# A change to a kernel

A Trainium2 kernel in raw Bass. Each change is traced through the code before it is run; then its result is given, and at the end why.

## The inputs

From the reference program:

~~~python
kernel_name = 'mk_metaformer_d1_conv_nchw384_r4_fc019b'
~~~

The reference program's inputs, by name, type and shape:

~~~text
x: float32 [1, 96, 48, 48]
L0_conv_w_qkv: float32 [288, 96]
L0_conv_b_qkv: float32 [288]
L0_conv_w_dw: float32 [288, 1, 3, 3]
L0_conv_b_dw: float32 [288]
L0_conv_w_proj: float32 [96, 96]
L0_conv_b_proj: float32 [96]
L0_conv_temperature: float32 [8, 1, 1]
L0_conv_a1: float32 [1]
L0_conv_a2: float32 [1]
L0_conv_a3: float32 [1]
L0_conv_a4: float32 [1]
L0_ffn_gate_w: float32 [96, 4]
L0_ffn_gate_b: float32 [4]
L0_ffn_w1: float32 [4, 96, 384]
L0_ffn_b1: float32 [4, 384]
L0_ffn_w2: float32 [4, 384, 96]
L0_ffn_b2: float32 [4, 96]
~~~

## The kernel

This version passes the check below. Parts that the changes do not touch are left out, as marked.

~~~python
import concourse.bass as bass
from concourse import mybir
from contextlib import ExitStack
F32 = mybir.dt.float32
F32R = mybir.dt.float32r
BF16 = mybir.dt.bfloat16
I32 = mybir.dt.int32
ALU = mybir.AluOpType
ACT = mybir.ActivationFunctionType
AX = mybir.AxisListType
C = 96
IMG = 48
TOK = IMG * IMG
# ... lines 14 to 22 left out
NH = E * HT
CH = 384
NCH = TOK // CH
TPC = CH // 128
NT = TOK // 128
# ... lines 28 to 36 stand in the diff
GO_PARTS = ((0, 0, 3), (0, 3, 9), (1, 9, 18))
BY_VECTOR_2 = (0, 1, 2, 3, 4, 5, 6, 7, 13, 14, 15, 16, 17)
BY_SCALAR_2 = (8, 9, 10, 11, 12)
SCALAR_TILES = {1: (8, 9), 2: (10, 11, 12)}
TURNS_IN_FIRST = ((), (), (), (1,), (2,), (3, 4))
WHOLE = {0: (0, 1, 2, 3, 4), 1: (1, 2), NCH - 1: (4, 5)}
# ... lines 43 to 48 left out
HB = 3
BANK = 512
# ... lines 51 to 54 left out
P_GATE = P_PROJ + C
P_DW = P_GATE + E
P_SPLIT = P_DW + 27
P_BDW = P_SPLIT
P_PW = P_BDW + 3
P_BPROJ = P_PW + C
P_TEMP = P_BPROJ + 1
P_A = P_TEMP + 1
P_B2 = P_A + 4
P_END = P_B2 + E
K_ID = 0
K_BLK = K_ID + 128
# ... lines 67 to 82 stand in the diff
    return tuple(e for e in range(E) if (HT * e + HT - 1) // 2 == q)
def gated_now(c, p):
    if is_chunk(c, 0):
        return ()
    if is_chunk(c, 1):
        return SECOND_CHUNK.get(p, ())
    if p < LAG:
        return tuple((c - 1, e) for e in finished(p - LAG + NPAIR))
    return tuple((c, e) for e in finished(p - LAG))
def is_kept(c, e):
    return isinstance(c, int) and c * E + e < KEPT
def is_whole(c, p):
    return isinstance(c, int) and p in WHOLE.get(c, ())
# ... lines 96 to 112 left out
def build(nc, x, xt, par, b1, w1, w2, const, sel, gbias, out):
    ctx = ExitStack()
    with ctx:
        def sb(name, shape, dt=F32):
            return ctx.enter_context(nc.sbuf_tensor(name, shape, dt))
        def sem(name):
            return ctx.enter_context(nc.semaphore(name))
        psum = ctx.enter_context(nc.psum_tensor("psum", [128, 8 * BANK], F32))
        def bank(b, rows=C, cols=BANK, at=0):
            return psum[0:rows, b * BANK + at:b * BANK + at + cols]
        xs = sb("xs", [C, TOK])
        pars = sb("pars", [C + 1, P_END])
        cst = sb("cst", [128, K_END])
        ident = cst[:, K_ID:K_ID + 128]
        ident_b = sb("ident_b", [128, 128], BF16)
# ... lines 128 to 130 left out
        wx = sb("wx", [C + 1, XW])
# ... lines 132 to 134 left out
        w2s = sb("w2s", [128, NH * C])
        w2_hi = sb("w2_hi", [128, NH * C], F32R)
        w2_lo = sb("w2_lo", [128, NH * C], F32R)
        xT = sb("xT", [128, NT * C])
        xnT = sb("xnT", [128, NT * C])
        stats = sb("stats", [128, NT * 6])
        mv = sb("mv", [128, NT * 2])
# ... lines 142 to 146 left out
        xn_hi = sb("xn_hi", [C + 1, TOK], F32R)
        xn_lo = sb("xn_lo", [C + 1, TOK], F32R)
        var = sb("var", [128, NT])
        seed = sb("seed", [128, NT])
        nhalf = sb("nhalf", [128, NT])
        newton = sb("newton", [128, NT])
        newton2 = sb("newton2", [128, NT])
        nmr = sb("nmr", [128, NT])
        pooled = sb("pooled", [C, 3 * PAD * PAD])
# ... lines 156 to 163 stand in the diff
        kp_lo = sb("kp_lo", [C, PAD * PAD], F32R)
        idle_b = sb("idle_b", [128, BANK], BF16)
        sqj = sb("sqj", [C, PIX])
        qpart = sb("qpart", [C, PIX])
        ssq = sb("ssq", [C, 4])
# ... lines 169 to 188 left out
        go = sb("go", [C + 1, TOK])
        pr = sb("pr", [C, PIX])
        gs = sb("gs", [128, NT * E])
        gm = sb("gm", [128, NT])
        ge = sb("ge", [128, NT * E])
        gsum = sb("gsum", [128, NT])
        grest = sb("grest", [128, NT * E])
        gcmp = sb("gcmp", [128, NT * E * E])
        grank = sb("grank", [128, NT * E])
        gate = sb("gate", [128, NT * E])
        gparts = sb("gparts", [128, NT * 3 * E], BF16)
        gateT = sb("gateT", [128, TOK], BF16)
        gb = sb("gb", [C, E * CH])
        hf = sb("hf", [128, 2 * 2 * CH])
        h_hi = sb("h_hi", [128, HB * 2 * CH], F32R)
        h_whole = sb("h_whole", [128, HB * 2 * CH])
        h_lo = sb("h_lo", [128, HB * 2 * CH], F32R)
        y0 = sb("y0", [C, KEPT * CH])
        yg = sb("yg", [C, E * CH])
        x_in = sem("x_in")
        xt_in = [sem(f"xt_in{i}") for i in range(3)]
        sel_in, gbias_in = sem("sel_in"), sem("gbias_in")
# ... lines 211 to 217 stand in the diff
        diag_set, qd_set = sem("diag_set"), sem("qd_set")
        qp_split = sem("qp_split")
        sel_set = sem("sel_set")
        w_split = sem("w_split")
        w_high = sem("w_high")
# ... lines 223 to 228 stand in the diff
        kconv_done, k_ready = sem("kconv_done"), sem("k_ready")
        qmm_done, qconv_done = sem("qmm_done"), sem("qconv_done")
        vtap_done, v_ready, qtap_done = sem("vtap_done"), sem("v_ready"), sem("qtap_done")
        ssq_done, knorm_done, khat_ready = sem("ssq_done"), sem("knorm_done"), sem("khat_ready")
        qkT_done, qkT_copied = sem("qkT_done"), sem("qkT_copied")
        score_done = sem("score_done")
        nmax_done, exp_done = sem("nmax_done"), sem("exp_done")
        att_ready, attT_done, attT_copied = sem("att_ready"), sem("attT_done"), sem("attT_copied")
        av_done, gelu_o, proj_done, proj_ready = sem("av_done"), sem("gelu_o"), sem("proj_done"), sem("proj_ready")
        x2_ready = sem("x2_ready")
        gsub_done, gexp_done, gparts_done = sem("gsub_done"), sem("gexp_done"), sem("gparts_done")
        gT_done, gT_copied = sem("gT_done"), sem("gT_copied")
        l1_done, gelu_done, h_split, l2_done = sem("l1_done"), sem("gelu_done"), sem("h_split"), sem("l2_done")
        hi_copied = sem("hi_copied")
        gb_done, gb_copied, y_gated, acc_done = sem("gb_done"), sem("gb_copied"), sem("y_gated"), sem("acc_done")
        y0_done = sem("y0_done")
        gcompared = sem("gcompared")
        out_done = sem("out_done")
# ... lines 247 to 254 left out
        def per_expert(t):
            return t[:, :].unsqueeze(2).broadcast_to([128, NT, E])
        def grid(ap):
            return ap.rearrange("p (a b) -> p a b", b=POOL)
        def turn_bank(i, c):
            if i == 0:
                return 4 + c % 2
            return 5 - c % 2 if c else 2
        def x2_tile(k, n=C, at=0):
            b, t = (7, k) if k < TPC else (4 + (k - TPC) // XP, (k - TPC) % XP)
            return bank(b, 128, n, at=t * XW + at)
        def bank_tiles(b):
            return range(TPC) if b == 7 else range(TPC + (b - 4) * XP, TPC + (b - 3) * XP)
        def wait_normalised(engine, tiles):
            for order, which in ((BY_VECTOR_2, "by_vector"), (BY_SCALAR_2, "by_scalar")):
                last = max((order.index(k) + 1 for k in tiles if k in order), default=0)
                if last:
                    engine.wait_ge(ln[1][which], last)
# ... lines 273 to 276 left out
        def x2_views(ap, c):
            px = CH // 4
            xv = cols(xs, c).rearrange("p (n f) -> p n f", f=4)
            return xv, cols(ap, c, px).unsqueeze(2).broadcast_to([C, px, 4])
        def xt_part(i):
            return slice(XT_PARTS[i] * C, XT_PARTS[i + 1] * C)
        def cols(ap, c, n=CH):
            return ap[:, bass.ds(c * n, n)]
        @block.sync
        def _(sp):
# ... lines 287 to 292 left out
            sp.dma_start(w2s[:, :].rearrange("p (j d) -> p j d", d=C),
                         w2.rearrange("e (t p) d -> p (e t) d", p=128)).then_inc(w2_in, 16)
# ... lines 295 to 297 left out
            with sp.Fori(0, NCH) as c:
                sp.wait_ge(acc_done, c * E + E)
                sp.dma_start(out[:, bass.ds(c * CH, CH)], cols(xs, c)).then_inc(out_done, 16)
            sp.wait_ge(out_done, 16 * NCH)
        @block.gpsimd
        def _(pool):
            def low(dst, src, hi, done):
# ... lines 305 to 339 stand in the diff
            pool.wait_ge(ones_set, 2)
            pool.wait_ge(sel_in, 16)
            pool.tensor_copy(sel_b[0:3 * E, :], sels[:, :]).then_inc(sel_set, 1)
            pool.wait_ge(sel_set, 2)
            pool.wait_ge(x_in, 16)
# ... lines 345 to 347 left out
            for c in range(NCH):
                if c == HALF:
# ... lines 350 to 352 left out
            pool.wait_ge(x2_ready, NCH)
            for c in range(NCH):
                for e in range(E if c < NCH - 1 else E - 1):
# ... lines 356 to 358 left out
                    pool.tensor_tensor(cols(xs, c), cols(xs, c), cols(yg, e), ALU.add).then_inc(acc_done, 1)
        @block.scalar
        def _(act):
            act.dma_start(pars[0:C, :], par[0:C, :]).then_inc(par_in, 16)
            act.dma_start(pars[C:C + 1, :], par[C:C + 1, :]).then_inc(par_in, 16)
# ... lines 364 to 412 stand in the diff
                act.activation(qkc[:, half], bank(4 + b, cols=HP), ACT.Identity,
                               bias=pars[0:C, P_BDW + 1:P_BDW + 2]).then_inc(k_ready, 1)
                act.wait_ge(k_ready, b + 1)
                act.activation(sqj[:, b * HP:(b + 1) * HP], qkc[:, half], ACT.Square,
                               accum_out=ssq[:, 1 + 2 * b:2 + 2 * b]).then_inc(ssq_done, 1)
            act.wait_ge(knorm_done, 1)
            act.activation(khat[:, :], qkc[:, PIX:], ACT.Copy, scale=rnorm[:, 1:2]).then_inc(khat_ready, 1)
            for g in (1, 0):
                for b in range(2):
                    act.wait_ge(qkT_done, 2 * (1 - g) + b + 1)
                    act.activation(qkT[:, g * PIX + b * HP:g * PIX + (b + 1) * HP],
                                   bank(2 + 4 * g + b, cols=HP), ACT.Copy).then_inc(qkT_copied, 1)
            act.wait_ge(nmax_done, 1)
            act.activation(ex[:, :], sc[:, :], ACT.Exp, bias=nmax[:, 0:1]).then_inc(exp_done, 1)
            for b, t0, t1 in GO_PARTS:
# ... lines 428 to 430 left out
                act.activation(go[0:C, t0 * 128:t1 * 128].rearrange("p (n f) -> p n f", f=4),
                               bank(2 + b, cols=px, at=first).unsqueeze(2).broadcast_to([C, px, 4]),
                               ACT.Gelu).then_inc(gelu_o, 1)
            def projection(b):
# ... lines 435 to 441 stand in the diff
                act.wait_ge(l1_done, c * NPAIR + p + 1)
                src = psum[:, (p % 2) * 2 * BANK:(p % 2 + 1) * 2 * BANK].rearrange(
                    "p (j n) -> p j n", n=BANK)[:, :, 0:CH]
                if is_whole(c, p):
                    if not (is_chunk(c, 0) and p < HB):
                        act.wait_ge(l2_done, 2 * (c * NPAIR + p - HB + 1))
                    act.activation(cols(h_whole, p % HB, 2 * CH).rearrange("p (j n) -> p j n", n=CH), src,
# ... lines 449 to 452 left out
                if high_by_scalar(c, p):
                    act.wait_ge(l2_done, 2 * (c * NPAIR + p - HB + 1))
                    act.activation(cols(h_hi, p % HB, 2 * CH).rearrange("p (j n) -> p j n", n=CH), src, ACT.Gelu)
                act.activation(cols(hf, p % 2, 2 * CH).rearrange("p (j n) -> p j n", n=CH), src,
                               ACT.Gelu).then_inc(gelu_done, 1)
            def gates(c, e):
# ... lines 459 to 461 left out
                act.activation(cols(gb, e), bank(4 + e % 2, cols=CH), ACT.Copy).then_inc(gb_copied, 1)
            def take_gates(b):
                act.wait_ge(gT_done, b + 1)
                act.activation(gateT[0:3 * E, b * 768:(b + 1) * 768],
                               psum[0:3 * E, (4 + b % 2) * BANK:(4 + b % 2) * BANK + 384].bitcast(BF16),
                               ACT.Copy).then_inc(gT_copied, 1)
            def keep_outputs(c, q):
                for e in finished(q):
                    if c * E + e < KEPT:
                        act.wait_ge(l2_done, c * NH + (e + 1) * HT)
                        act.activation(cols(y0, c * E + e), bank(7 - e % 2, cols=CH), ACT.Identity,
                                       bias=pars[0:C, P_B2 + e:P_B2 + e + 1]).then_inc(y0_done, 1)
            def chunk(c):
                for p in range(NPAIR):
                    gelu(c, p)
                    if is_chunk(c, 0):
                        if p == 1:
                            act.wait_ge(raw_taken, 2)
# ... lines 480 to 486 stand in the diff
                        if p >= LAG:
                            keep_outputs(c, p - LAG)
                    if is_chunk(c, 1):
                        if p == TURN_GATES_AT:
                            act.wait_ge(ones_set, 2)
                            take_gates(0)
                            take_gates(1)
# ... lines 494 to 500 stand in the diff
                        gates(d, e)
            chunk(0)
            chunk(1)
            with act.Fori(2, NCH - 1) as c:
                chunk(c)
            chunk(NCH - 1)
            for q in range(NPAIR - LAG, NPAIR):
                for e in finished(q):
                    gates(NCH - 1, e)
        @block.vector
        def _(dve):
            chain = [0]
            def link(ins, beside=None, step=0):
                chain[0] += 1
                ins.then_inc(dve_chain, 1)
                if beside:
                    beside(step)
                dve.wait_ge(dve_chain, chain[0])
            def rsqrt(y, v, nh, t, u, beside=None):
                dve.tensor_scalar(nh, v, -0.5, None, ALU.mult)
                link(dve.tensor_scalar(y.bitcast(I32), v.bitcast(I32), -0.5, 1597463007.0, ALU.mult, ALU.add),
                     beside, 1)
                link(dve.tensor_tensor(t, y, y, ALU.mult), beside, 2)
                link(dve.tensor_tensor(t, t, nh, ALU.mult), beside, 3)
                dve.scalar_tensor_tensor(y, t, 1.5, y, ALU.add, ALU.mult)
                link(dve.scalar_tensor_tensor(u, t, 1.5, t, ALU.add, ALU.mult), beside, 4)
                link(dve.scalar_tensor_tensor(t, t, 1.5, u, ALU.add, ALU.mult), beside, 5)
                link(dve.scalar_tensor_tensor(y, t, 1.5, y, ALU.add, ALU.mult), beside, 6)
# ... lines 529 to 538 stand in the diff
                dve.wait_ge(l2_done, 2 * (n - HB + 1))
                h = cols(hf, p % 2, 2 * CH)
                hi, lo = cols(h_hi, p % HB, 2 * CH), cols(h_lo, p % HB, 2 * CH)
                if not high_by_scalar(c, p):
                    dve.tensor_copy(hi, h).then_inc(hi_copied, 1)
                    dve.wait_ge(hi_copied, hi_count(c, p))
                dve.tensor_tensor(lo, h, hi.bitcast(F32), ALU.subtract).then_inc(h_split, 1)
            def second_norm():
                moments = mv[:, :].rearrange("p (t k) -> p t k", k=2)
                done = ln[1]["stats"]
                def statistics(k):
                    dve.wait_ge(x2T_done, k + 1 if k == TPC - 1 else (k + XP - TPC) // XP * XP + TPC)
                    dve.bn_stats(stats[:, k * 6:(k + 1) * 6], x2_tile(k)).then_inc(done, 1)
                def normalise(k):
                    dve.tensor_scalar(xnT[:, k * C:(k + 1) * C], x2_tile(k), seed[:, k:k + 1], None,
                                      ALU.mult).then_inc(ln[1]["by_vector"], 1)
                def scale(z, beside):
                    for k in range(z.start, z.stop):
                        dve.wait_ge(done, k + 1)
                        ins = dve.bn_aggr(mv[:, 2 * k:2 * k + 2], stats[:, k * 6:(k + 1) * 6])
                    link(ins, beside, 0)
                    link(dve.tensor_scalar(var[:, z], moments[:, z, 1], 1e-5, None, ALU.add))
                    return rsqrt(seed[:, z], var[:, z], nhalf[:, z], newton[:, z], newton2[:, z], beside)
                def beside_first(step):
                    if step >= 2:
                        statistics(TPC + step - 2)
                for k in range(TPC):
                    statistics(k)
                link(scale(slice(0, TPC), beside_first))
                for k in range(TPC):
                    normalise(k)
                dve.tensor_tensor(by_tile(gs)[:, 0:TPC], bank(7, 128, TPC * XW).rearrange(
                    "p (t n) -> p t n", n=XW)[:, :, C:XW],
                                  seed[:, 0:TPC].unsqueeze(2).broadcast_to([128, TPC, E]),
# ... lines 573 to 579 stand in the diff
                raw = psum[:, 4 * BANK:7 * BANK].rearrange("p (b n) -> p b n", n=BANK)[:, :, 0:XP * XW].rearrange(
                    "p b (t n) -> p b t n", n=XW)[:, :, :, C:XW]
                rstd = seed[:, TPC:].rearrange("p (b t) -> p b t", t=XP).unsqueeze(3).broadcast_to([128, 3, XP, E])
                dve.tensor_tensor(gs[:, TPC * E:].rearrange("p (b t e) -> p b t e", t=XP, e=E), raw, rstd,
                                  ALU.mult).then_inc(raw_taken, 1)
                for k in BY_VECTOR_2[TPC:]:
                    normalise(k)
            def first_norm():
                moments = mv[:, :].rearrange("p (t k) -> p t k", k=2)
                done = ln[0]["stats"]
                def statistics(k):
                    if k in XT_PARTS:
                        dve.wait_ge(xt_in[XT_PARTS.index(k)], 16)
                    dve.bn_stats(stats[:, k * 6:(k + 1) * 6], xT[:, k * C:(k + 1) * C]).then_inc(done, 1)
                def normalise(k):
                    dve.tensor_scalar(xnT[:, k * C:(k + 1) * C], xT[:, k * C:(k + 1) * C], mv[:, 2 * k:2 * k + 1],
                                      seed[:, k:k + 1], ALU.subtract, ALU.mult).then_inc(ln[0]["by_vector"], 1)
                def scale(z, beside):
                    for k in range(z.start, z.stop):
                        dve.wait_ge(done, k + 1)
                        ins = dve.bn_aggr(mv[:, 2 * k:2 * k + 2], stats[:, k * 6:(k + 1) * 6])
                    link(ins, beside, 0)
                    link(dve.tensor_scalar(var[:, z], moments[:, z, 1], 1e-6, None, ALU.add))
                    link(rsqrt(seed[:, z], var[:, z], nhalf[:, z], newton[:, z], newton2[:, z], beside))
# ... lines 604 to 635 stand in the diff
                if first:
                    return dve.tensor_scalar(grid(o), tap(g, t), w, pars[0:C, P_BDW + g:P_BDW + g + 1], ALU.mult,
                                             ALU.add)
                dve.wait_ge(done, t)
                return dve.scalar_tensor_tensor(grid(o), tap(g, t), w, grid(o), ALU.mult, ALU.add)
# ... lines 641 to 646 left out
            def v_beside(step):
                if KNORM_AT + step < 9:
                    v_tap(KNORM_AT + step)
# ... lines 650 to 653 left out
            for b in range(2):
                dve.wait_ge(qmm_done, b + 1)
                q = qkc[:, b * HP:(b + 1) * HP]
                dve.tensor_tensor(q, bank(b, cols=HP), qpart[:, b * HP:(b + 1) * HP],
                                  ALU.add).then_inc(qconv_done, 1)
                dve.wait_ge(qconv_done, b + 1)
                ins = dve.scalar_tensor_tensor(sqj[:, b * HP:(b + 1) * HP], q, 1.0, q, ALU.mult, ALU.mult,
# ... lines 661 to 664 left out
            link(dve.tensor_tensor(rqt[:, :], rnorm[:, 0:1], pars[0:C, P_TEMP:P_TEMP + 1], ALU.mult))
            dve.wait_ge(score_done, 1)
            link(dve.scalar_tensor_tensor(sc_blk[:, :], bank(0, cols=C), rqt[:, 0:1], cst[0:C, K_BLK:K_BLK + C],
                                          ALU.mult, ALU.mult))
# ... lines 669 to 673 left out
            link(dve.tensor_tensor(sq3(ahead), other, own, ALU.subtract))
# ... lines 675 to 687 left out
            dve.tensor_tensor(att_blk[:, :].rearrange("p (h d) -> p h d", d=DH),
                              att[:, :].unsqueeze(1).broadcast_to([C, HEADS, DH]),
                              cst[0:C, K_BLK:K_BLK + C].rearrange("p (h d) -> p h d", d=DH),
                              ALU.mult).then_inc(att_ready, 1)
            dve.wait_ge(attT_done, 1)
            dve.tensor_copy(attT[:, :], bank(1, cols=C)).then_inc(attT_copied, 1)
            def scores_less_maximum():
# ... lines 695 to 699 left out
                dve.tensor_tensor(by_tile(gs), by_tile(gs), per_expert(gm), ALU.subtract).then_inc(gsub_done, 1)
            def compare_experts():
                dve.wait_ge(gsub_done, 1)
                g4 = gcmp[:, :].rearrange("p (t i j) -> p t i j", i=E, j=E)
                other = by_tile(gs).unsqueeze(2).broadcast_to([128, NT, E, E])
                own = by_tile(gs).unsqueeze(3).broadcast_to([128, NT, E, E])
# ... lines 706 to 711 left out
            def weigh_experts():
                dve.wait_ge(gcompared, E)
                dve.wait_ge(gexp_done, 1)
                dve.tensor_scalar(gs[:, :], ge[:, :], -1.0, 1.0, ALU.mult, ALU.add)
                link(dve.tensor_scalar(ge[:, :], ge[:, :], 1.0, None, ALU.add))
                link(dve.reciprocal(gs[:, :], gs[:, :]))
                link(dve.tensor_tensor(ge[:, :], ge[:, :], gs[:, :], ALU.mult))
                dve.tensor_reduce(gm[:, :], by_tile(ge), AX.X, ALU.add)
                link(dve.scalar_tensor_tensor(gate[:, :], grank[:, :], 2.0, ge[:, :], ALU.is_lt, ALU.mult))
                link(dve.tensor_reduce(gsum[:, :], by_tile(gate), AX.X, ALU.add))
                link(dve.scalar_tensor_tensor(gm[:, :], gm[:, :], 1e-9, gsum[:, :], ALU.mult, ALU.add))
                link(dve.reciprocal(gsum[:, :], gm[:, :]))
                link(dve.tensor_tensor(by_tile(gate), by_tile(gate), per_expert(gsum), ALU.mult))
                part = gparts[:, :].rearrange("p (t k e) -> p t k e", k=3, e=E)
                link(dve.tensor_copy(part[:, :, 0], by_tile(gate)))
                link(dve.tensor_tensor(by_tile(grest), by_tile(gate), part[:, :, 0], ALU.subtract))
                link(dve.tensor_copy(part[:, :, 1], by_tile(grest)))
                dve.tensor_tensor(part[:, :, 2], by_tile(grest), part[:, :, 1], ALU.subtract).then_inc(gparts_done, 1)
            def output(c, e):
# ... lines 731 to 733 left out
                if is_kept(c, e):
                    dve.wait_ge(y0_done, c * E + e + 1)
                    dve.tensor_tensor(cols(yg, e), cols(y0, c * E + e), cols(gb, e), ALU.mult).then_inc(y_gated, 1)
                else:
                    dve.wait_ge(l2_done, c * NH + (e + 1) * HT)
                    dve.scalar_tensor_tensor(cols(yg, e), bank(7 - e % 2, cols=CH),
                                             pars[0:C, P_B2 + e:P_B2 + e + 1], cols(gb, e),
                                             ALU.add, ALU.mult).then_inc(y_gated, 1)
# ... lines 742 to 760 stand in the diff
                chunk(c)
            chunk(NCH - 1)
            for q in range(NPAIR - LAG, NPAIR):
                for e in finished(q):
                    output(NCH - 1, e)
            dve.wait_ge(y_gated, NCH * E)
            dve.wait_ge(acc_done, NCH * E - 1)
            dve.tensor_tensor(cols(xs, NCH - 1), cols(xs, NCH - 1), cols(yg, E - 1), ALU.add).then_inc(acc_done, 1)
        @block.tensor
        def _(pe):
            def idle(n, b):
                for _ in range(n):
                    pe.matmul(bank(b, 128), idle_b[:, 0:128], idle_b[:, :], start=True, stop=True)
# ... lines 774 to 781 stand in the diff
                        wait_normalised(pe, bank_tiles(turn_bank(1, c)))
                    elif c in (3, 4):
                        pe.wait_ge(ln[1]["lo"], c - 1)
                    elif c == 5:
                        pe.wait_ge(gb_copied, 1)
                which = "by_scalar" if c in BY_SCALAR else "by_vector"
                ahead = sum((d in BY_SCALAR) == (c in BY_SCALAR) for d in range(c)) * TPC
                for t in range(TPC):
                    k = c * TPC + t
                    if i == 0:
                        pe.wait_ge(ln[0][which], ahead + t + 1)
                    ins = pe.transpose(bank(turn_bank(i, c), cols=128, at=t * 128), xnT[:, k * C:(k + 1) * C], ident)
                ins.then_inc(ln[i]["turned"], 1)
            def three(o, w_hi, w_lo, m_hi, m_lo, start=True, stop=True):
                pe.matmul(o, w_hi, m_hi, start=start, stop=False)
                pe.matmul(o, w_lo, m_hi, start=False, stop=False)
                return pe.matmul(o, w_hi, m_lo, start=False, stop=stop)
            pe.wait_ge(idle_set, 1)
            idle(IDLE["start"], 3)
            pe.wait_ge(cst_in, 16)
            pe.wait_ge(ident_in, 16)
# ... lines 803 to 828 stand in the diff
                        d = slice(t * C, (t + 1) * C)
                        pe.matmul(bank(at + b, cols=HP), w_hi[:, d], tap_of(t, p_hi, b), start=(t == taps[0]),
                                  stop=False)
                        pe.matmul(bank(at + b, cols=HP), w_lo[:, d], tap_of(t, p_hi, b), start=False, stop=False)
                    pe.wait_ge(split, 2)
                    for t in taps:
# ... lines 835 to 841 stand in the diff
            pe.wait_ge(pool_done, V_POOLED)
            pe.wait_ge(qd_set, 2 * (9 - Q_TAPS))
            pe.wait_ge(qp_split, 1)
            conv(0, range(Q_TAPS, 9), qd_hi, qd_lo, qp_hi, qp_lo, qp_split, qmm_done)
            def turn(g, b):
                for t in range(TB // 2):
                    at = b * HP + t * C
                    src = khat[:, at:at + C] if g else qkc[:, at:at + C]
                    ins = pe.transpose(bank(2 + 4 * g + b, cols=C, at=t * C), src, ident[0:C, 0:C])
                ins.then_inc(qkT_done, 1)
            def prefill(tiles):
                for k in tiles:
                    ins = pe.matmul(x2_tile(k, XW), xs[:, k * 128:(k + 1) * 128], cst[0:C, K_CEN:K_END],
                                    start=k in (0, TPC, TPC + XP, TPC + 2 * XP), stop=False, skip_group_check=True)
                return ins
            pe.wait_ge(x_in, 16)
            pe.wait_ge(wx_set, 2)
# ... lines 859 to 868 left out
            for j in range(TB):
                ins = pe.matmul(bank(0, cols=C), qkT[:, j * C:(j + 1) * C], qkT[:, PIX + j * C:PIX + (j + 1) * C],
# ... lines 871 to 873 left out
            idle(IDLE["softmax"], 3)
            pe.wait_ge(att_ready, 1)
            pe.transpose(bank(1, cols=C), att_blk[:, :], ident[0:C, 0:C]).then_inc(attT_done, 1)
            pe.wait_ge(attT_copied, 1)
            pe.wait_ge(v_ready, 1)
            for b in range(2):
                pe.matmul(bank(2 + b, cols=HP), attT[:, :], vc[:, b * HP:(b + 1) * HP],
                          start=True, stop=True).then_inc(av_done, 1)
            pe.wait_ge(go_set, 1)
            for n, (b, t0, t1) in enumerate(GO_PARTS):
                pe.wait_ge(gelu_o, n + 1)
                for k in range(t0, t1):
                    pe.matmul(x2_tile(k, XW), go[:, k * 128:(k + 1) * 128], wx[:, :], start=False, stop=True,
                              skip_group_check=True).then_inc(x2T_done, 1)
            def projection(b):
                pe.matmul(bank(1 + 2 * b, cols=HP), pars[0:C, P_PROJ:P_PROJ + C],
                          go[0:C, b * 4 * HP:(b + 1) * 4 * HP].rearrange("p (n f) -> p n f", f=4)[:, :, 0],
                          start=True, stop=True).then_inc(proj_done, 1)
            projection(0)
            turn_back(1, 0)
            projection(1)
            def turn_gates(b):
# ... lines 896 to 898 left out
                if b < 2:
                    pe.wait_ge(ln[1]["lo"], 4 + b)
                else:
                    pe.wait_ge(gT_copied, 1)
                dst = psum[0:3 * E, (4 + b % 2) * BANK:(4 + b % 2) * BANK + 384].bitcast(BF16)
                for t in range(6):
                    k = b * 6 + t
                    ins = pe.transpose(dst[:, t * 128:(t + 1) * 128],
# ... lines 907 to 912 stand in the diff
            pe.wait_ge(w_split, 2)
            def first_product(c, p):
                for j in (2 * p, 2 * p + 1):
                    w = slice(j * 128, (j + 1) * 128)
                    ins = three(bank(2 * (p % 2) + j % 2, 128, CH), w1_hi[:, w], w1_lo[:, w], cols(xn_hi, c),
                                cols(xn_lo, c))
                ins.then_inc(l1_done, 1)
            def spread(c, e):
                if not (is_chunk(c, 0) and e < 2):
                    pe.wait_ge(gb_copied, c * E + e - 1)
                    if is_chunk(c, 0) and e == 2:
                        pe.wait_ge(ln[1]["lo"], NCH)
                elif e == 0:
                    pe.wait_ge(gT_copied, 3)
                pe.matmul(bank(4 + e % 2, cols=CH), sel_b[:, e * C:(e + 1) * C], cols(gateT, c),
# ... lines 928 to 937 left out
            def second_product(c, q):
# ... lines 939 to 942 left out
                for j in (2 * q, 2 * q + 1):
# ... lines 944 to 946 left out
                    o = bank(7 - e % 2, cols=CH)
                    w = slice(j * C, (j + 1) * C)
                    at = (q % HB) * 2 * CH + (j % 2) * CH
                    if is_whole(c, q):
                        ins = pe.matmul(o, w2s[:, w], h_whole[:, at:at + CH], start=(t == 0), stop=(t == HT - 1))
# ... lines 952 to 955 left out
            def chunk(c):
                for p in range(NPAIR):
                    if not (is_chunk(c, 0) and p < 2):
                        pe.wait_ge(gelu_done, c * NPAIR + p - 1)
                    if p == 0 and isinstance(c, int) and c:
                        pe.wait_ge(ln[1]["hi"], c + 1)
                        pe.wait_ge(ln[1]["lo"], c + 1)
# ... lines 963 to 983 left out
            pe.wait_ge(ln[1]["lo"], NCH)
# ... lines 985 to 1039 left out
~~~

## The check

Each version is built for the chip and then run in the instruction-level simulator with its race detector on. The run must end, and the outputs must be finite and agree with the reference within bounds. A version can fail by a data race, a semaphore race, a deadlock, NaN or inf, wrong values, a read of memory that it has not written, or a refusal by the build. The simulator fills memory that was never written with NaN and refuses most reads of bytes that still belong to an earlier tile.

## Change 1, to the kernel above

~~~diff
--- before.py
+++ after.py
@@ -28,9 +28,9 @@
 HALF = NCH // 2
 NPAIR = NH // 2
 LAG = 2
-IDLE = {"start": 24, "softmax": 2, "turned": 1}
-IDLE_TURN = (0, 3, 3, 0, 0, 0)
-BY_SCALAR = (1, 4, 5)
+IDLE = {"start": 27, "softmax": 2, "turned": 1}
+BY_SCALAR = (1, 3, 5)
+FIRST = 6
 XT_PARTS = (0, 3, 9, 18)
 XP = 5
 XW = C + E
@@ -67,16 +67,13 @@
 K_TRI = K_BLK + C
 K_CEN = K_TRI + DH * DH
 K_END = K_CEN + XW
-QKV_ORDER = ((1, 0), (1, 1), (1, 2), (0, 0), (0, 1), (1, 3), (1, 4), (1, 5), (0, 2), (0, 3), (0, 4), (0, 5),
-             (2, 0), (2, 1), (2, 2), (2, 3), (2, 4), (2, 5))
-SECOND_HALF_TURNS = {(1, 3): (3, 4), (1, 4): (5,)}
-POOL_ORDER = ((1, 0), (0, 0), (1, 1), (1, 2), (0, 1), (0, 2), (2, 0), (2, 1), (2, 2))
-PAIR_BANK = {(1, 0): 0, (1, 1): 2, (0, 0): 6, (1, 2): 0, (0, 1): 2, (0, 2): 6, (2, 0): 0, (2, 1): 2, (2, 2): 6}
-POOLED_BEFORE = {(1, 2): (1, 0), (0, 1): (1, 1), (0, 2): (0, 0), (2, 0): (1, 2), (2, 1): (0, 1), (2, 2): (0, 2)}
-LOWS_AFTER_POOL = {(0, 0): (3, 4), (1, 1): (5,)}
-K_POOLED = 1 + POOL_ORDER.index((1, 2))
-Q_POOLED = 1 + POOL_ORDER.index((0, 2))
-V_POOLED = len(POOL_ORDER)
+PAIR_ORDER = ((1, 0), (0, 0), (2, 0), (1, 1), (0, 1), (1, 2), (0, 2), (2, 1), (2, 2))
+QKV_ORDER = tuple((g, 2 * h + i) for g, h in PAIR_ORDER for i in range(2))
+PAIR_BANK = {pair: (0, 2, 6)[i % 3] for i, pair in enumerate(PAIR_ORDER)}
+TURNS_AHEAD = {(1, 0): (0, 1), (1, 2): (2, 3), (0, 3): (4,), (1, 4): (5,)}
+K_POOLED = 1 + PAIR_ORDER.index((1, 2))
+Q_POOLED = 1 + PAIR_ORDER.index((0, 2))
+V_POOLED = len(PAIR_ORDER)
 Q_TAPS = 3
 KNORM_AT = 8
 def finished(q):
@@ -156,8 +153,8 @@
         qkc = sb("qkc", [C, 2 * PIX])
         qkT = sb("qkT", [C, 2 * PIX])
         vc = sb("vc", [C, PIX])
-        par_hi = sb("par_hi", [C + 1, P_SPLIT], F32R)
-        par_lo = sb("par_lo", [C + 1, P_SPLIT], F32R)
+        dw_hi = sb("dw_hi", [C, 27], F32R)
+        dw_lo = sb("dw_lo", [C, 27], F32R)
         diag_hi = sb("diag_hi", [C, 9 * C], F32R)
         diag_lo = sb("diag_lo", [C, 9 * C], F32R)
         kp_hi = sb("kp_hi", [C, PAD * PAD], F32R)
@@ -211,7 +208,7 @@
         par_in, ident_in, cst_in, w1_in, w2_in = sem("par_in"), sem("ident_in"), sem("cst_in"), sem("w1_in"), sem("w2_in")
         ones_set = sem("ones_set")
         idle_set = sem("idle_set")
-        par_split = sem("par_split")
+        dw_split = sem("dw_split")
         kp_split = sem("kp_split")
         lastrow_set, go_set = sem("lastrow_set"), sem("go_set")
         ident_set = sem("ident_set")
@@ -223,6 +220,7 @@
         dve_chain = sem("dve_chain")
         ln = [{n: sem(f"ln{i}_{n}") for n in
                ("stats", "rstd", "by_vector", "by_scalar", "turned", "hi", "lo")} for i in range(2)]
+        xn_copied = sem("xn_copied")
         x2_prefilled, x2T_done, raw_taken = sem("x2_prefilled"), sem("x2T_done"), sem("raw_taken")
         wx_mm, wx_set = sem("wx_mm"), sem("wx_set")
         qkv_done, pool_done = sem("qkv_done"), sem("pool_done")
@@ -305,35 +303,32 @@
                 return pool.tensor_tensor(dst, src, hi.bitcast(F32), ALU.subtract).then_inc(done, 1)
             pool.memset(pooled[:, :], 0.0).then_inc(ones_set, 1)
             pool.wait_ge(ones_set, 1)
-            pool.memset(xn_hi[C:C + 1, :].bitcast(F32), 1.0).then_inc(lastrow_set, 1)
-            pool.memset(xn_lo[C:C + 1, :].bitcast(F32), 0.0).then_inc(lastrow_set, 1)
-            pool.wait_ge(lastrow_set, 2)
+            pool.memset(go[C:C + 1, :], 1.0).then_inc(go_set, 1)
+            pool.wait_ge(go_set, 1)
             pool.wait_ge(par_in, 32)
-            pool.wait_ge(par_split, 1)
-            low(par_lo[:, :], pars[:, 0:P_SPLIT], par_hi[:, :], par_split)
-            pool.wait_ge(par_split, 2)
+            pool.wait_ge(dw_split, 1)
+            low(dw_lo[:, :], pars[0:C, P_DW:P_DW + 27], dw_hi[:, :], dw_split)
+            pool.wait_ge(dw_split, 2)
             pool.wait_ge(ident_in, 16)
             def low_diagonal(t):
-                w = P_DW + 9 + t
                 pool.tensor_scalar(diag_lo[:, t * C:(t + 1) * C], ident[0:C, 0:C],
-                                   par_lo[0:C, w:w + 1].bitcast(F32), None, ALU.mult).then_inc(diag_set, 1)
+                                   dw_lo[:, 9 + t:10 + t].bitcast(F32), None, ALU.mult).then_inc(diag_set, 1)
             for t in range(9):
                 low_diagonal(t)
             for t in range(Q_TAPS, 9):
-                w = P_DW + t
                 pool.tensor_scalar(qd_lo[:, t * C:(t + 1) * C], ident[0:C, 0:C],
-                                   par_lo[0:C, w:w + 1].bitcast(F32), None, ALU.mult).then_inc(qd_set, 1)
-            pool.memset(go[C:C + 1, :], 1.0).then_inc(go_set, 1)
-            pool.wait_ge(go_set, 1)
+                                   dw_lo[:, t:t + 1].bitcast(F32), None, ALU.mult).then_inc(qd_set, 1)
+            pool.memset(xn_lo[C:C + 1, :].bitcast(F32), 0.0).then_inc(lastrow_set, 1)
+            pool.wait_ge(lastrow_set, 2)
             pool.wait_ge(ln[0]["by_vector"], NT - 3 * len(BY_SCALAR))
             pool.wait_ge(w_high, 1)
             low(w1_lo[:, :], w1s[:, :], w1_hi[:, :], w_split)
-            pool.wait_ge(w_high, 2)
-            low(w2_lo[:, :], w2s[:, :], w2_hi[:, :], w_split)
             pool.wait_ge(kp_split, 1)
             low(kp_lo[:, :], pooled[:, PAD * PAD:2 * PAD * PAD], kp_hi[:, :], kp_split)
             pool.wait_ge(qp_split, 1)
             low(qp_lo[:, :], pooled[:, 0:PAD * PAD], qp_hi[:, :], qp_split)
+            pool.wait_ge(w_high, 2)
+            low(w2_lo[:, :], w2s[:, :], w2_hi[:, :], w_split)
             pool.memset(gateT[:, :].bitcast(F32), 0.0).then_inc(ones_set, 1)
             pool.memset(sel_b[:, :].bitcast(F32), 0.0).then_inc(sel_set, 1)
             pool.wait_ge(sel_set, 1)
@@ -364,49 +359,52 @@
             act.dma_start(cst[:, 0:K_BLK], const[:, 0:K_BLK]).then_inc(ident_in, 16)
             act.dma_start(cst[:, K_BLK:], const[:, K_BLK:]).then_inc(cst_in, 16)
             act.wait_ge(par_in, 32)
-            act.activation(par_hi[:, :], pars[:, 0:P_SPLIT], ACT.Copy).then_inc(par_split, 1)
-            act.wait_ge(ident_in, 16)
-            for t in range(9):
-                w = P_DW + 9 + t
-                act.activation(diag_hi[:, t * C:(t + 1) * C], ident[0:C, 0:C], ACT.Copy,
-                               scale=pars[0:C, w:w + 1]).then_inc(diag_set, 1)
+            act.activation(dw_hi[:, :], pars[0:C, P_DW:P_DW + 27], ACT.Copy).then_inc(dw_split, 1)
             act.wait_ge(wx_mm, 1)
             act.activation(cst[0:C, K_CEN + C:K_END], bank(6, cols=E), ACT.Copy).then_inc(wx_set, 1)
             def normalise(c):
-                act.wait_ge(ln[0]["rstd"], 1 + c // HALF)
+                act.wait_ge(ln[0]["rstd"], 1 if c * TPC < FIRST else 2)
                 for k in range(c * TPC, (c + 1) * TPC):
                     act.activation(xnT[:, k * C:(k + 1) * C], xT[:, k * C:(k + 1) * C], ACT.Identity,
                                    scale=seed[:, k:k + 1], bias=nmr[:, k:k + 1]).then_inc(ln[0]["by_scalar"], 1)
             def normalise_x2(k):
                 act.activation(xnT[:, k * C:(k + 1) * C], x2_tile(k), ACT.Copy,
                                scale=seed[:, k:k + 1]).then_inc(ln[1]["by_scalar"], 1)
-            def take_high(i, c):
-                act.wait_ge(ln[i]["turned"], c + 1)
-                act.activation(cols(xn_hi, c)[0:C], bank(turn_bank(i, c), cols=CH), ACT.Copy).then_inc(ln[i]["hi"], 1)
+            def copy_turned(c):
+                act.wait_ge(ln[0]["turned"], c + 1)
+                act.activation(cols(go, c)[0:C], bank(turn_bank(0, c), cols=CH), ACT.Copy).then_inc(xn_copied, 1)
+            def take_high(c):
+                act.wait_ge(ln[1]["turned"], c + 1)
+                act.activation(cols(xn_hi, c)[0:C], bank(turn_bank(1, c), cols=CH), ACT.Copy).then_inc(ln[1]["hi"], 1)
             normalise(1)
-            take_high(0, 0)
-            take_high(0, 1)
-            take_high(0, 2)
+            copy_turned(0)
+            copy_turned(1)
             act.wait_ge(wx_mm, 2)
             act.activation(wx[:, :], bank(7, C + 1, XW), ACT.Copy).then_inc(wx_set, 1)
+            act.wait_ge(ident_in, 16)
+            for t in range(9):
+                w = P_DW + 9 + t
+                act.activation(diag_hi[:, t * C:(t + 1) * C], ident[0:C, 0:C], ACT.Copy,
+                               scale=pars[0:C, w:w + 1]).then_inc(diag_set, 1)
+            normalise(3)
+            copy_turned(2)
+            copy_turned(3)
+            normalise(5)
+            copy_turned(4)
+            copy_turned(5)
             act.wait_ge(w1_in, 32)
             act.activation(w1_hi[:, :], w1s[:, :], ACT.Copy).then_inc(w_high, 1)
-            normalise(4)
-            take_high(0, 3)
-            normalise(5)
-            take_high(0, 4)
-            take_high(0, 5)
-            act.wait_ge(w2_in, 16)
-            act.activation(w2_hi[:, :], w2s[:, :], ACT.Copy).then_inc(w_high, 1)
             for t in range(Q_TAPS, 9):
                 w = P_DW + t
                 act.activation(qd_hi[:, t * C:(t + 1) * C], ident[0:C, 0:C], ACT.Copy,
                                scale=pars[0:C, w:w + 1]).then_inc(qd_set, 1)
-            act.activation(ident_b[:, :], ident, ACT.Copy).then_inc(ident_set, 1)
             act.wait_ge(pool_done, K_POOLED)
             act.activation(kp_hi[:, :], pooled[:, PAD * PAD:2 * PAD * PAD], ACT.Copy).then_inc(kp_split, 1)
             act.wait_ge(pool_done, Q_POOLED)
             act.activation(qp_hi[:, :], pooled[:, 0:PAD * PAD], ACT.Copy).then_inc(qp_split, 1)
+            act.wait_ge(w2_in, 16)
+            act.activation(w2_hi[:, :], w2s[:, :], ACT.Copy).then_inc(w_high, 1)
+            act.activation(ident_b[:, :], ident, ACT.Copy).then_inc(ident_set, 1)
             for b in range(2):
                 half = slice(PIX + b * HP, PIX + (b + 1) * HP)
                 act.wait_ge(kconv_done, b + 1)
@@ -435,7 +433,7 @@
                 act.wait_ge(proj_done, b + 1)
                 act.activation(pr[:, b * HP:(b + 1) * HP], bank(1 + 2 * b, cols=HP), ACT.Identity,
                                bias=pars[0:C, P_BPROJ:P_BPROJ + 1]).then_inc(proj_ready, 1)
-            take_high(1, 0)
+            take_high(0)
             projection(0)
             projection(1)
             def gelu(c, p):
@@ -480,7 +478,7 @@
                         for k in SCALAR_TILES.get(p, ()):
                             normalise_x2(k)
                         for d in TURNS_IN_FIRST[p]:
-                            take_high(1, d)
+                            take_high(d)
                         if p == 3:
                             act.wait_ge(gsub_done, 1)
                             act.activation(ge[:, :], gs[:, :], ACT.Tanh, scale=0.5).then_inc(gexp_done, 1)
@@ -494,7 +492,7 @@
                         if p == TURN_GATES_AT + 1:
                             take_gates(2)
                         if p == TURN_GATES_AT + 2:
-                            take_high(1, 5)
+                            take_high(5)
                         if p < LAG:
                             keep_outputs(0, p - LAG + NPAIR)
                     for d, e in gated_now(c, p):
@@ -529,10 +527,10 @@
                 link(dve.tensor_tensor(t, y, y, ALU.mult), beside, 7)
                 link(dve.tensor_tensor(t, t, nh, ALU.mult), beside, 8)
                 return dve.scalar_tensor_tensor(y, t, 1.5, y, ALU.add, ALU.mult)
-            def low_from_bank(i, c):
-                dve.wait_ge(ln[i]["hi"], c + 1)
-                dve.tensor_tensor(cols(xn_lo, c)[0:C], bank(turn_bank(i, c), cols=CH),
-                                  cols(xn_hi, c)[0:C].bitcast(F32), ALU.subtract).then_inc(ln[i]["lo"], 1)
+            def low_from_bank(c):
+                dve.wait_ge(ln[1]["hi"], c + 1)
+                dve.tensor_tensor(cols(xn_lo, c)[0:C], bank(turn_bank(1, c), cols=CH),
+                                  cols(xn_hi, c)[0:C].bitcast(F32), ALU.subtract).then_inc(ln[1]["lo"], 1)
             def split(c, p):
                 n = c * NPAIR + p
                 dve.wait_ge(gelu_done, n + 1)
@@ -573,7 +571,7 @@
                                   ALU.mult).then_inc(raw_taken, 1)
                 for k in range(TPC + 7, NT):
                     if k == NT - 2:
-                        low_from_bank(1, 0)
+                        low_from_bank(0)
                     statistics(k)
                 scale(slice(TPC, NT), None).then_inc(ln[1]["rstd"], 1)
                 dve.wait_ge(ln[1]["rstd"], 1)
@@ -604,32 +602,34 @@
                     dve.scalar_tensor_tensor(nmr[:, z], moments[:, z, 0], -1.0, seed[:, z], ALU.mult,
                                              ALU.mult).then_inc(ln[0]["rstd"], 1)
                 def beside_first(step):
-                    statistics(9 + step)
+                    statistics(FIRST + step)
                 def beside_second(step):
-                    if step < 3:
-                        normalise(6 + step)
-                    elif step in (4, 6, 8):
-                        low_from_bank(0, step // 2 - 2)
-                for k in range(9):
+                    if step == 6:
+                        pool(1, 0)
+                for k in range(FIRST):
                     statistics(k)
-                scale(slice(0, 9), beside_first)
-                for k in range(3):
+                scale(slice(0, FIRST), beside_first)
+                for k in range(TPC):
                     normalise(k)
-                scale(slice(9, 18), beside_second)
-                for k in range(9, 12):
-                    normalise(k)
-            dve.memset(idle_b[:, :].bitcast(F32), 0.0).then_inc(idle_set, 1)
-            first_norm()
-            dve.wait_ge(ones_set, 1)
-            for g, h in POOL_ORDER:
+                for k in range(FIRST + 9, NT):
+                    statistics(k)
+                scale(slice(FIRST, NT), beside_second)
+                for c in (2, 4):
+                    for k in range(c * TPC, (c + 1) * TPC):
+                        normalise(k)
+            def pool(g, h):
                 dve.wait_ge(qkv_done, 1 + QKV_ORDER.index((g, 2 * h + 1)))
                 b = PAIR_BANK[g, h]
                 src = psum[0:C, b * BANK:(b + 2) * BANK].rearrange("p (c n) -> p c n", n=BANK)[:, :, 0:CH].rearrange(
                     "p c (a b f) -> p c a b f", b=POOL, f=4)
                 dst = padded(g)[:, 1 + 8 * h:9 + 8 * h, 1:1 + POOL].rearrange("p (c a) b -> p c a b", c=2)
                 dve.tensor_reduce(dst, src, AX.X, ALU.max).then_inc(pool_done, 1)
-                for c in LOWS_AFTER_POOL.get((g, h), ()):
-                    low_from_bank(0, c)
+            dve.memset(idle_b[:, :].bitcast(F32), 0.0).then_inc(idle_set, 1)
+            dve.memset(xn_hi[C:C + 1, :].bitcast(F32), 1.0).then_inc(lastrow_set, 1)
+            dve.wait_ge(ones_set, 1)
+            first_norm()
+            for g, h in PAIR_ORDER[1:]:
+                pool(g, h)
             dve.wait_ge(pool_done, V_POOLED)
             def whole_tap(g, t, first, o, done):
                 w = pars[0:C, P_DW + 9 * g + t:P_DW + 9 * g + t + 1]
@@ -742,19 +742,19 @@
             def chunk(c):
                 for p in range(NPAIR):
                     if is_chunk(c, 1) and p == TURN_GATES_AT + 2:
-                        low_from_bank(1, 5)
+                        low_from_bank(5)
                     if not is_whole(c, p):
                         split(c, p)
                     for d, e in gated_now(c, p):
                         output(d, e)
             second_norm()
             scores_less_maximum()
-            low_from_bank(1, 1)
+            low_from_bank(1)
             compare_experts()
-            low_from_bank(1, 2)
+            low_from_bank(2)
             weigh_experts()
-            low_from_bank(1, 3)
-            low_from_bank(1, 4)
+            low_from_bank(3)
+            low_from_bank(4)
             split(0, NPAIR - 1)
             chunk(1)
             with dve.Fori(2, NCH - 1) as c:
@@ -774,8 +774,7 @@
             def turn_back(i, c):
                 if i == 0:
                     if c >= 2:
-                        pe.wait_ge(ln[0]["lo"], c - 1)
-                    idle(IDLE_TURN[c], turn_bank(0, c))
+                        pe.wait_ge(xn_copied, c - 1)
                 else:
                     wait_normalised(pe, range(c * TPC, (c + 1) * TPC))
                     if c in (1, 2):
@@ -803,26 +802,22 @@
             pe.wait_ge(par_in, 32)
             pe.matmul(bank(6, cols=E), cst[0:C, K_CEN:K_CEN + C], pars[0:C, P_GATE:P_GATE + E],
                       start=True, stop=True).then_inc(wx_mm, 1)
-            for d in range(HALF):
-                turn_back(0, d)
-            pe.wait_ge(wx_set, 1)
-            pe.matmul(bank(7, C + 1, XW), pars[0:C, P_PW:P_PW + C + 1], cst[0:C, K_CEN:K_END],
-                      start=True, stop=True).then_inc(wx_mm, 1)
-            pe.wait_ge(par_split, 2)
-            pe.wait_ge(lastrow_set, 2)
-            for g, c in QKV_ORDER:
-                for d in SECOND_HALF_TURNS.get((g, c), ()):
+            pe.wait_ge(go_set, 1)
+            for i, (g, c) in enumerate(QKV_ORDER):
+                for d in TURNS_AHEAD.get((g, c), ()):
                     turn_back(0, d)
-                if g == 1:
-                    pe.wait_ge(ln[0]["lo"], c + 1)
-                pair = (g, c // 2)
-                if (g, c) == (0, 0):
+                pe.wait_ge(xn_copied, c + 1)
+                if i == 2:
+                    pe.wait_ge(wx_set, 1)
+                    pe.matmul(bank(7, C + 1, XW), pars[0:C, P_PW:P_PW + C + 1], cst[0:C, K_CEN:K_END],
+                              start=True, stop=True).then_inc(wx_mm, 1)
+                elif i == 5:
                     pe.wait_ge(wx_set, 2)
-                if c % 2 == 0 and pair in POOLED_BEFORE:
-                    pe.wait_ge(pool_done, 1 + POOL_ORDER.index(POOLED_BEFORE[pair]))
+                if i % 2 == 0 and i >= 6:
+                    pe.wait_ge(pool_done, i // 2 - 2)
                 w = slice(P_QKV + g * C, P_QKV + (g + 1) * C)
-                three(bank(PAIR_BANK[pair] + c % 2, cols=CH), par_hi[:, w], par_lo[:, w], cols(xn_hi, c),
-                      cols(xn_lo, c)).then_inc(qkv_done, 1)
+                pe.matmul(bank(PAIR_BANK[g, c // 2] + c % 2, cols=CH), pars[:, w], cols(go, c),
+                          start=True, stop=True).then_inc(qkv_done, 1)
             def conv(at, taps, w_hi, w_lo, p_hi, p_lo, split, done):
                 for b in range(2):
                     for t in taps:
@@ -835,7 +830,7 @@
                         ins = pe.matmul(bank(at + b, cols=HP), w_hi[:, t * C:(t + 1) * C], tap_of(t, p_lo, b),
                                         start=False, stop=(t == 8))
                     ins.then_inc(done, 1)
-            pe.wait_ge(ln[0]["lo"], NCH)
+            pe.wait_ge(xn_copied, NCH)
             pe.wait_ge(diag_set, 18)
             pe.wait_ge(kp_split, 1)
             conv(4, range(9), diag_hi, diag_lo, kp_hi, kp_lo, kp_split, kconv_done)
@@ -907,6 +902,7 @@
                                        gparts[:, k * 3 * E:(k + 1) * 3 * E], ident_b[:, :])
                 ins.then_inc(gT_done, 1)
             idle(IDLE["turned"], 0)
+            pe.wait_ge(lastrow_set, 2)
             pe.wait_ge(proj_ready, 1)
             pe.wait_ge(ln[1]["hi"], 1)
             pe.wait_ge(ln[1]["lo"], 1)
~~~

### Trace

**Step 1, the diff in order.**
- Constants: `BY_SCALAR` (1,3,5), `FIRST`=6, `PAIR_ORDER`, derived `QKV_ORDER`, `PAIR_BANK`, `TURNS_AHEAD`, pooled counts.
- Buffers: `par_hi/par_lo` go, `dw_hi/dw_lo` [96, 27] F32R come. Semaphores: `dw_split`, `xn_copied`.
- Pool: `go` row 96 is set early, the `xn_hi` row leaves, the `xn_lo` row comes later, the lows of w2 come after kp and qp.
- Scalar: `copy_turned` into `go`; diagonals, w1, w2 and `ident_b` reordered; `take_high` only for the second norm.
- Vector: the first norm is split 6/12, `pool(1, 0)` runs inside the second `scale`, and the `xn_hi` row memset is added.
- Tensor: turns are mixed into QKV, with one fp32 matmul per (g, c) from `pars` and `go`; there is a late `lastrow_set` wait.

**Step 2, orders and banks.** `QKV_ORDER` is i0 (1,0), i1 (1,1), i2 (0,0), i3 (0,1), i4 (2,0), i5 (2,1), i6 (1,2), i7 (1,3), i8 (0,2), i9 (0,3), i10 (1,4), i11 (1,5), i12 (0,4), i13 (0,5), i14 to i17 for v chunks 2 to 5. Pair banks run 0, 2, 6 repeatedly. Reuse of a bank by pair n needs pair n-3 pooled, so the count is n-2. The code waits `i // 2 - 2`: i6 waits 1, i10 waits 3, i16 waits 6. These match, since `pool_done` rises in `PAIR_ORDER`, with (1,0) first. `pool` waits for `qkv_done` 2n+2, which covers both halves.

**Step 3, pooled totals.** k pairs sit at indices 0, 3, 5, so `K_POOLED`=6. q pairs sit at 0, 1+3=4 and 1, with (0,0)=1, (0,1)=4, (0,2)=6, so `Q_POOLED`=7. The first q index stated there was loose; the last one is 6 and 7 is right. `V_POOLED`=9. Each split reads complete data.

**Step 4, statistics in the first norm.** Six statistics come first. `beside_first` takes steps 0 to 8, hence tiles 6 to 14, and includes the `xt_in[2]` wait at k=9. The added loop does 15 to 17. All eighteen precede the second `scale`, whose `done` waits go to 18. Are any seed columns missing? Slices 0:6 and 6:18 cover 18. The scalar engine's `normalise(1)` reads columns 3 to 5 after rstd 1 while the second scale writes only 6 to 17, so they are disjoint. `normalise(3)` has 9 >= 6 and waits for rstd 2, whose increment rides on the `nmr` write after a linked rsqrt.

**Step 5, counts for turns.** Vector chunks are 0, 2, 4 with ahead 0, 3, 6; scalar chunks 1, 3, 5 with ahead 0, 3, 6. The vector engine issues tiles 0-2, 6-8, 12-14 and the scalar engine 3-5, 9-11, 15-17. Pool's wait is 18-9=9, reachable.

**Step 6, can the new interleaving deadlock?** The dangerous one is `pool(1, 0)` at step 6 of the second scale, before rstd 2. It needs `qkv_done` 2. That needs i0 and i1, which need turns 0 and 1, by_vector 3, by_scalar 3 and `xn_copied` 2. `normalise(1)` needs only rstd 1, and vector tiles 0-2 are issued before the second scale. The tensor engine also needs `go_set`, from Pool's second memset. No edge returns to rstd 2.
Next, the scalar engine waits `wx_mm` 2. The tensor engine issues that at i2 after `wx_set` 1, which the scalar engine has already given. Then comes `normalise(3)` with rstd 2, free once step 6 passes.
At i6 turns 2 and 3 need `xn_copied` 1 and 2, by_vector 6 and by_scalar 6. Both are issued before any `xn_copied` 3 wait, so `copy_turned(2)` and `(3)` follow. At i9 turn 4 needs `xn_copied` 3 and by_vector 9. At i10 turn 5 needs `xn_copied` 4 and by_scalar 9; `normalise(5)` follows `copy_turned(3)`. Then i10 waits 5, which `copy_turned(4)` supplies. Meanwhile i8 waits `pool_done` 2, given by the vector engine after its normalisations. The cycle is absent.

**Step 7, turn banks.** Turns use banks 4 and 5 alternately. Turn c waits `xn_copied` c-1, meaning the copy of chunk c-2 from the same bank. The k convolution at banks 4 and 5 waits `xn_copied` 6, so it cannot collide with the last copies.

**Step 8, banks 6 and 7 against the wx products.** The first wx product sits in bank 6 and its scalar read gives `wx_set` 1, waited at i2 before i4 writes bank 6. The second lands in bank 7; i5 waits `wx_set` 2 before writing bank 7. The start idles use bank 3, which is the tensor engine's own until i3. Prefill comes after the `V_POOLED` wait, so banks 6 and 7 have been drained.

**Step 9, `go` as operand.** `pars[:, w]` has 97 partitions and so has `cols(go, c)`, both plain F32 like the existing `go` by `wx` product. Row 96 of `pars` is covered by `par_in` 32, and row 96 of `go` by `go_set`. Rows 0-95 are covered by `xn_copied` c+1. The output is 96 by 384 fp32 words, under one bank. Is the later Gelu into `go` a write-after-read race? The scalar engine has earlier waited `kconv_done`, incremented by tensor instructions behind all QKV matmuls, and the Trainium skill's TensorE page says matmuls finish in program order. It closes there. The bias row stays 1.0.

**Step 10, depthwise splits.** k weights were at `P_DW + 9 + t` and are now `dw_lo[:, 9 + t]`; q is `t`. Both agree with the sliced copy. Pool waits `dw_split` 1 before the subtract and 2 before use. `diag_set` totals 9+9=18, `qd_set` 6+6=12. The tensor engine waits on both, so the removed `par_split` wait has no remaining reader in the printed lines.

**Step 11, last rows.** `xn_hi` row 96 is written by the vector engine and `xn_lo` row 96 by Pool; each adds one to `lastrow_set`, and every wait asks for 2, which no single one can meet. The sole readers printed are `first_product`, after the new wait. Partition 96 is a legal quadrant start, and the F32 bitcast form is kept.

**Step 12, reordered weight splits.** Pool now needs w_high 1, kp, qp, w_high 2; the scalar engine supplies w1, kp, qp, w2 in that order. The kp and qp copies depend on `pool_done`, which does not depend on Pool's lows. The tensor engine's kp low wait is therefore satisfied, and `w_split` 2 is needed only later. `ident_b` is merely later; no wait on `ident_set` is printed.

**Step 13, names and arithmetic.** The closure `pool` is defined before `first_norm()` is called, and `padded` was used at that spot before. `ones_set` is now waited before the first pooled write. All printed `take_high` and `low_from_bank` calls take one argument. Space shrinks. Plain fp32 QKV products lose nothing in accuracy.

**Step 14, weighing.** No fault stands. The riskiest new access is the read of banks 0-1 by `pool(1, 0)` within the rsqrt chain, closed by `dve.wait_ge(qkv_done, ...)` with value 2. Remaining doubt lies in left-out lines that could still name a removed buffer or semaphore count. The forecast is a pass.

Verdict before the run: it passes the check (chance of passing: 88 in 100).

### Result

The version passed the check. It also gave the right result on a Trainium2 chip.

## Why change 1 passed

A near version failed with a data race:

~~~text
RaceCondition: Serialization hazard (Pool instruction with Q7 core 0 writing SBUF partitions 96-111 then Pool instruction with Q7 core 6 writing SBUF partitions 96-111): the earlier instruction is Pool instruction #24 and engine Pool is only synchronized with Pool instructions through #8 when the current instruction issues; two Q7 cores both reading, or both writing, the same 16 SBUF partitions at the same time can corrupt data and hang the Pool engine (seen on trn2 hardware). Make the Pool engine wait for the earlier instruction's completion before it issues the current one.
Earlier instruction:
[cut]
~~~

From that version to this one:

~~~diff
--- before.py
+++ after.py
@@ -305,4 +305,5 @@
             pool.wait_ge(ones_set, 1)
             pool.memset(go[C:C + 1, :], 1.0).then_inc(go_set, 1)
+            pool.wait_ge(go_set, 1)
             pool.wait_ge(par_in, 32)
             pool.wait_ge(dw_split, 1)
@@ -319,4 +320,5 @@
                                    dw_lo[:, t:t + 1].bitcast(F32), None, ALU.mult).then_inc(qd_set, 1)
             pool.memset(xn_lo[C:C + 1, :].bitcast(F32), 0.0).then_inc(lastrow_set, 1)
+            pool.wait_ge(lastrow_set, 2)
             pool.wait_ge(ln[0]["by_vector"], NT - 3 * len(BY_SCALAR))
             pool.wait_ge(w_high, 1)
~~~

The place most likely to break is Pool's last-row memset followed by a Pool write over more than 96 partitions. `pool.memset(xn_lo[C:C + 1, :].bitcast(F32), 0.0)` starts at partition 96. The Q7 cores are counted from the operand's start partition, so core 0 writes 96-111 there. A later operand starting at 0 and passing partition 96 has core 6 on that group. The low parts of `dw_lo`, `diag_lo` and `qd_lo` between them use 96 partitions, so cores 0 to 5.

`pool.wait_ge(lastrow_set, 2)` stands between. Two increments exist, this memset's and the vector memset's of `xn_hi`, so value 2 requires the Pool memset to be complete.

Without the added waits the near version fails with exactly this shape: core 0 then core 6 on partitions 96-111. Its #24 is the `xn_lo` memset. The second is likely `low(w1_lo[:, :], ...)`, the next compute instruction; the message does not name it, and `w1_lo`'s shape is left out.

The rule comes from the message; the GPSIMD page adds that consecutive Pool instructions are no barrier between cores. The old kernel had the same wait right after its row memsets.

The trace in hindsight. The forecast was right. The deadlock walk in step 6 and the bank reuse in steps 2, 7 and 8 carried it, and their recounted values agree with the code. Step 3 corrects its own first index. The real risk was never raised: step 11 reads `lastrow_set` only as protection for `first_product` and never asks which Q7 core writes partition 96 on Pool. Steps 10 and 12 passed Pool's neighbours without that test. The pass settles the open doubt about names and counts in left-out lines. Steps 12 and 14 rested partly on those lines.

To carry over. When a Pool memset of a single row such as partition 96 is moved among other Pool work, count the Q7 cores from each operand's start partition, and check that a completion wait separates it from the next Pool instruction that reaches the same 16 partitions with another core.
